# A change to a kernel

A Trainium2 kernel in raw Bass. Each change is traced through the code before it is run; then its result is given, and at the end why.

## The inputs

From the reference program:

~~~python
kernel_name = 'mk_sandwich_d1_jaxref_r8_205f3d'
~~~

The reference program's inputs, by name, type and shape:

~~~text
L0_attn_x: float32 [2, 1024, 128]
L0_attn_Wq: float32 [128, 128]
L0_attn_Wk: float32 [128, 128]
L0_attn_Wv: float32 [128, 256]
L0_attn_Wg: float32 [128, 256]
L0_attn_Wgk1: float32 [128, 16]
L0_attn_Wgk2: float32 [16, 128]
L0_attn_bgk2: float32 [128]
L0_attn_Wo: float32 [256, 128]
L0_attn_rms_w: float32 [64]
L0_ffn_wqkv: float32 [2, 128, 1536]
L0_ffn_q_scale: float32 [2, 64]
L0_ffn_k_scale: float32 [2, 64]
L0_ffn_wo: float32 [2, 512, 128]
L0_ffn_ln_g: float32 [2, 128]
L0_ffn_ln_b: float32 [2, 128]
L0_ffn_w1: float32 [2, 128, 682]
L0_ffn_b1: float32 [2, 682]
L0_ffn_w2: float32 [2, 341, 128]
L0_ffn_b2: float32 [2, 128]
~~~

## The kernel

This version passes the check below. Parts that the changes do not touch are left out, as marked.

~~~python
from contextlib import ExitStack
import concourse.bass as bass
from concourse import mybir
F32 = mybir.dt.float32
BF16 = mybir.dt.bfloat16
U32 = mybir.dt.uint32
ALU = mybir.AluOpType
ACT = mybir.ActivationFunctionType
AX = mybir.AxisListType
P = 128
EPS = 1e-5
LN2 = 0.6931471805599453
def wait(engine, semaphore, count):
    if isinstance(count, int) and count <= 0:
        return
    engine.wait_ge(semaphore, count)
def build_program(nc, x, Wq, Wk, Wv, Wg, Wgk1, Wgk2, bgk2, Wo, rms_w,
                  wqkv, q_scale, k_scale, wo, ln_g, ln_b, w1, b1, w2, b2,
                  square_consts, rotary_cos, rotary_sin, out):
    B, T, D = x.shape
    TILES_PER_BATCH = T // P
    NT = B * TILES_PER_BATCH
    NP = TILES_PER_BATCH
# ... lines 24 to 28 left out
    DEPTH, _, QKV = wqkv.shape
# ... lines 30 to 37 left out
    GROUP = 4
    assert B == 2 and D == P and 2 * CH == P and 2 * W == P
    ctx = ExitStack()
    with ctx:
# ... lines 42 to 57 left out
        scales = sb("scales", DEPTH * 2 * DH)
# ... lines 59 to 66 left out
        columns = sb("columns", 4 + 2 * DEPTH + DEPTH * 2 * NJ)
        bgk2_col, rms_col = columns[:, 0:1], columns[:, 1:2]
        eps_col, norm_bias_col = columns[:, 2:3], columns[:, 3:4]
        half_power = rstd_half[:, :]
        lng_col = [columns[:, 4 + l:5 + l] for l in range(DEPTH)]
        lnb_col = [columns[:, 4 + DEPTH + l:5 + DEPTH + l] for l in range(DEPTH)]
        B1_AT = 4 + 2 * DEPTH
        wqkv_sb = sb("wqkv_sb", DEPTH * QKV)
        wo_sb = sb("wo_sb", DEPTH * PAIRS * D)
        w1_sb = sb("w1_sb", DEPTH * 2 * HID)
        w2_sb = sb("w2_sb", DEPTH * NJ * D)
# ... lines 78 to 81 left out
        x_attn = sb("x_attn", NT * D)
        ping, pong = sb("ping", NT * D), sb("pong", NT * D)
        stream = [(ping, pong)[l % 2] for l in range(DEPTH + 1)]
        middle = sb("middle", (NT + 2) * D)
        z_t = sb("z_t", NT * P)
        def tile_of(buf, n):
            return buf[:, bass.ds(n * D, D)]
# ... lines 89 to 140 left out
        st_z = sb("st_z", 6)
        mv_z = sb("mv_z", 2)
        ln_z = sb("ln_z", 1)
        rstd_z = sb("rstd_z", 1)
        zn = sb("zn", 2 * P)
        st_o = sb("st_o", NT * 6)
        mv_o = sb("mv_o", NT * 2)
        rstd_o = sb("rstd_o", NT)
        var_o = sb("var_o", NT)
        shift_o = sb("shift_o", 2 * B)
        xo, res = x_in, stream[DEPTH - 1]
        d = sems("d_ident d_const d_masks d_x0 d_x1 d_x2 d_low d_qk d_vg d_out_w d_gcols d_rms d_qkv d_cols d_scales d_tab d_ffn d_even d_odd d_out")
        s = sems(
            "zero_state zero_scores zero_pool cast_consts col_consts w1t_done w1t_ready wgk_done wgk_ready wout_ready "
            "x_stats x_aggr x_ln x_rstd xn_ready xt_done xnt_ready vg_done proj_done v_ready "
            "gin_ready gexp_ready glog_ready gsig_ready gate_ready gk_done kabs_ready kexp_ready "
            "ksoft_ready gmin_ready logsig_ready cum_ready dlast_ready decq_ready deck_ready qg_ready kd_ready "
            "at_done half_done kdt_done atm_ready kdtok_ready kv_done u0_ready u1_ready s0_ready s1_ready intra_done go_done "
            "osq_ready oss_ready oln_ready or_ready og1_ready og2_ready ogt_done ogt_ready y_done y_stats y_aggr "
            "y_ln y_rstd yn_ready x1_ready f_stats f_aggr f_ln f_rstd xf_ready "
            "table_ready cos_ready xtr_done ht_ready qk_done rot_ready sq_ready ss_ready ssc_ready ssl_ready inv_ready "
            "add_ready qr_ready qkt_done qkt_ready v_done vcur_ready vlow_ready vup_ready sc_done max_ready sub_ready "
# ... lines 163 to 169 stand in the diff
        block = ctx.enter_context(nc.Block())
        def iterate(engine, step, first=-2, end=NT + 2, before={}):
            for k in range(first, end):
                if k in before:
                    before[k]()
                step(k, k % 2)
        def staged(fn, k, parity, lag, *args):
            n = k + lag
            if isinstance(n, int) and not 0 <= n < NT:
                return
            fn(n, (parity + lag) % 2, *args)
        def paired(fn, k, lag):
            if 0 <= k + lag < NP:
                fn(k + lag, (k + lag) % 2)
        def pair_of(buf, t):
            return buf[:, t * PW:(t + 1) * PW]
        HC = B * 2 * CH
        def head_at(b, h):
            return (b * 2 + h // 2) * CH
        def y_cols(t):
            return bank[0][:, PW:PW + B * D]
        FREE_PAIR, FREE_TILE = 4, 3
# ... lines 192 to 194 left out
        LAST = NT - 1
# ... lines 196 to 199 left out
        def added_bank(m, g, half):
            return 1 + half if (m, g) == (DEPTH - 1, NG - 1) else product_bank(g, half)
        def capped(count, most):
            return min(count, most) if isinstance(count, int) else count
        @block.sync
        def _(sp):
            xv = x_in[:, :].rearrange("p (n d) -> p n d", d=D)
            for b in range(B):
                sp.dma_start(xv[:, b, :], x[b, 0:P, :]).then_inc(d["d_x0"], 16)
            sp.dma_start(consts[:, 0:P], square_consts[:, 0:P]).then_inc(d["d_ident"], 16)
            sp.dma_start(wgk1_sb[:, :], Wgk1).then_inc(d["d_low"], 16)
            sp.dma_start(wgk2_sb[0:RANK, :], Wgk2).then_inc(d["d_low"], 16)
            sp.dma_start(columns[:, 0:1], bgk2.rearrange("(p a) -> p a", a=1)).then_inc(d["d_gcols"], 16)
            for b in range(B):
                sp.dma_start(xv[:, B + b, :], x[b, P:2 * P, :]).then_inc(d["d_x1"], 16)
            sp.dma_start(consts[:, P:4 * P], square_consts[:, P:4 * P]).then_inc(d["d_const"], 16)
            for b in range(B):
                sp.dma_start(xv[:, 2 * B + b:NT:B, :],
                             x[b, 2 * P:T, :].rearrange("(t p) d -> p t d", p=P)).then_inc(d["d_x2"], 16)
            sp.dma_start(wout_sb[:, :].rearrange("p (c n) -> p c n", c=2),
                         Wo.rearrange("(c p) n -> p c n", p=P)).then_inc(d["d_out_w"], 16)
            for h2 in range(P // GDV):
                sp.dma_start(columns[h2 * GDV:(h2 + 1) * GDV, 1:2],
                             rms_w.rearrange("(p a) -> p a", a=1)).then_inc(d["d_rms"], 16)
            sp.dma_start(consts[:, 4 * P:7 * P], square_consts[:, 4 * P:7 * P]).then_inc(d["d_masks"], 16)
            for l in range(DEPTH):
                for i, src in enumerate((q_scale, k_scale)):
                    sp.dma_start(scales[:, (l * 2 + i) * DH:(l * 2 + i + 1) * DH],
                                 src[l, :].partition_broadcast(P)).then_inc(d["d_scales"], 16)
            sp.dma_start(cos_base[:, :], rotary_cos).then_inc(d["d_tab"], 16)
            sp.dma_start(sin_base[:, :], rotary_sin).then_inc(d["d_tab"], 16)
            sp.dma_start(wqkv_sb[:, :].rearrange("p (l n) -> p l n", l=DEPTH),
                         wqkv.rearrange("l k n -> k l n")).then_inc(d["d_qkv"], 16)
            sp.dma_start(wo_sb[:, :].rearrange("p (l c n) -> p l c n", l=DEPTH, c=PAIRS),
                         wo.rearrange("l (c p) n -> p l c n", p=P)).then_inc(d["d_qkv"], 16)
            sp.dma_start(w1_sb[:, :].rearrange("p (l n) -> p l n", l=DEPTH),
                         w1.rearrange("l k n -> k l n")).then_inc(d["d_ffn"], 16)
            w2v = w2_sb[:, :].rearrange("p (l c n) -> p l c n", l=DEPTH, c=NJ)
            for l in range(DEPTH):
                sp.dma_start(w2v[:, l, 0:NJ - 1, :],
                             w2[l, 0:(NJ - 1) * P, :].rearrange("(c p) n -> p c n", p=P)).then_inc(d["d_ffn"], 16)
                sp.dma_start(w2v[0:ROWS[-1], l, NJ - 1, :], w2[l, (NJ - 1) * P:HID, :]).then_inc(d["d_ffn"], 16)
                sp.dma_start(w2v[ROWS[-1]:ROWS[-1] + 1, l, NJ - 1, :], b2[l:l + 1, :]).then_inc(d["d_ffn"], 16)
            with nc.allow_non_contiguous_dma(reason="per-partition columns of the small vectors"):
                sp.dma_start(columns[:, 4:4 + DEPTH], ln_g.rearrange("l p -> p l")).then_inc(d["d_cols"], 16)
                sp.dma_start(columns[:, 4 + DEPTH:4 + 2 * DEPTH],
                               ln_b.rearrange("l p -> p l")).then_inc(d["d_cols"], 16)
                for l in range(DEPTH):
                    for half in range(2):
                        at = B1_AT + (l * 2 + half) * NJ
                        sp.dma_start(columns[:, at:at + NJ - 1],
                                       b1[l, half * HID:half * HID + (NJ - 1) * P].rearrange("(j p) -> p j", p=P)
                                       ).then_inc(d["d_cols"], 16)
                        sp.dma_start(columns[0:ROWS[-1], at + NJ - 1:at + NJ],
                                       b1[l, half * HID + (NJ - 1) * P:(half + 1) * HID].rearrange("(p a) -> p a", a=1)
                                       ).then_inc(d["d_cols"], 16)
            for l in range(DEPTH):
                for n in range(NT):
                    N = NT * l + n
                    at = (n % 4) * D
                    sp.wait_ge(s["mid_ready"], N + 1)
                    wait(sp, s["zn_ready"], N - 3)
                    sp.dma_start(hcat[:, at:at + D // 2], middle[:, (n + 2) * D:(n + 2) * D + D // 2]
                                 ).then_inc(d[("d_even", "d_odd")[n % 2]], 16)
                    sp.dma_start(hcat[1:P, at + D // 2:at + D], middle[0:P - 1, (n + 2) * D + D // 2:(n + 3) * D]
                                 ).then_inc(d[("d_even", "d_odd")[n % 2]], 16)
# ... lines 266 to 279 stand in the diff
            pool.memset(v_mix[:, 0:2 * AH * VC], 0.0)
            pool.memset(middle[:, 0:2 * D], 0.0)
            for slot in range(2):
                at = (slot * NJ + NJ - 1) * GROUP * P
                pool.memset(hid[:, at:at + GROUP * P], 1.0)
            for b in range(B):
                ins = pool.memset(h_t[:, b * (T + 1):b * (T + 1) + 1], 0.0)
            ins.then_inc(s["zero_pool"], 1)
            pool.wait_ge(s["zero_pool"], 1)
            TB = TILES_PER_BATCH // 4
            def table_part(l, i, base_table, table, ready):
                c = slice(i * TB * 2 * DH, (i + 1) * TB * 2 * DH)
                sc_b = scales[:, l * 2 * DH:(l + 1) * 2 * DH].unsqueeze(1).to_broadcast([P, TB, 2 * DH])
                pool.tensor_tensor(table[:, c].rearrange("p (t c) -> p t c", c=2 * DH),
                                   base_table[:, c].rearrange("p (t c) -> p t c", c=2 * DH), sc_b, ALU.mult
                                   ).then_inc(s[ready], 1)
            def cos_part(l, i):
                table_part(l, i, cos_base, cos_t, "cos_ready")
            def sin_part(l, i):
                table_part(l, i, sin_base, sin_t, "table_ready")
            def first_cos_part():
                pool.wait_ge(d["d_tab"], 2 * 16)
                pool.wait_ge(d["d_scales"], 2 * DEPTH * 16)
                cos_part(0, 0)
            def decay_log(t, par):
# ... lines 305 to 307 left out
                pool.tensor_tensor(logsig[:, :], gk_min[:, :], gk_soft[:, :], ALU.subtract
                                   ).then_inc(s["logsig_ready"], 1)
            def normalise_x(t, par):
                wait(pool, s["x_rstd"], t + 1)
                wait(pool, s["xt_done"], t - 1)
                for b in range(B):
                    at = par * B + b
                    ins = pool.tensor_scalar(xn[:, at * P:(at + 1) * P], tile_of(x_in, t * B + b),
                                             mv_x[:, 2 * at:2 * at + 1], rstd_x[:, at:at + 1], ALU.subtract, ALU.mult)
                ins.then_inc(s["xn_ready"], 1)
            def decayed(o, u, par, c):
                pool.tensor_tensor(o.rearrange("p (b v) -> p b v", b=B), u[:, :].rearrange("p (b v) -> p b v", b=B),
                                   dlast[:, par * 2 * B + c:(par + 1) * 2 * B:2].unsqueeze(2).to_broadcast([P, B, GDV]),
                                   ALU.mult).then_inc(s[("s1_ready", "s0_ready")[c]], 1)
# ... lines 322 to 332 left out
            def gate_values(t, par):
                wait(pool, s["gsig_ready"], t + 1)
                wait(pool, s["og2_ready"], t - 1)
                c = slice(par * VW, (par + 1) * VW)
                pool.tensor_tensor(gate[:, c], gate_in[:, c], gate_sig[:, :], ALU.mult).then_inc(s["gate_ready"], 1)
            def gate_o(t, par):
# ... lines 339 to 341 left out
                c = slice(par * VW, (par + 1) * VW)
                pool.tensor_tensor(og2[:, c], og1[:, :], gate[:, c], ALU.mult).then_inc(s["og2_ready"], 1)
            def add_y(t, par):
                wait(pool, s["yn_ready"], t + 1)
                pool.tensor_tensor(pair_of(x_attn, t), pair_of(x_in, t), yn[:, par * PW:(par + 1) * PW], ALU.add
                                   ).then_inc(s["x1_ready"], 1)
            def normalise_f(t, par):
                wait(pool, s["f_rstd"], t + 1)
                for b in range(B):
                    at = par * B + b
                    ins = pool.tensor_scalar(tile_of(stream[0], t * B + b), tile_of(x_attn, t * B + b),
                                             mv_f[:, 2 * at:2 * at + 1], rstd_f[:, at:at + 1], ALU.subtract, ALU.mult)
                ins.then_inc(s["xf_ready"], 1)
            def gla_step(k, par):
# ... lines 356 to 361 left out
                if k < NP - 1:
# ... lines 363 to 365 left out
            for l in range(DEPTH):
                base = NT * l
                def rotate_add(n, par):
# ... lines 369 to 373 left out
                    pool.tensor_tensor(o, a, b[:, :, ::-1, :], ALU.add).then_inc(s["add_ready"], 1)
                def scale_qk(n, par):
# ... lines 376 to 379 left out
                    pool.tensor_tensor(a, a, inv[:, :].unsqueeze(2).to_broadcast([P, 2 * AH, DH]), ALU.mult
                                       ).then_inc(s["qr_ready"], 1)
                def mix_values(n, par):
# ... lines 383 to 386 left out
                    pool.tensor_scalar(v_mix[0:W, (n % 4) * W_:(n % 4 + 1) * W_], v_cur[0:W, par * W_:(par + 1) * W_],
                                       1.0, 0.0, ALU.mult, ALU.add).then_inc(s["vlow_ready"], 1)
                def keep_values(n, par):
# ... lines 390 to 395 left out
                    pool.tensor_scalar(v_mix[W:P, at:at + W_], v_cur[W:P, par * W_:(par + 1) * W_], 1.0, 0.0, ALU.mult, ALU.add
                                       ).then_inc(s["vup_ready"], 1)
                    wait(pool, s["vup_ready"], N + 1)
                def normalise_z(n, par):
# ... lines 400 to 402 left out
                    pool.tensor_scalar(zn[:, par * P:(par + 1) * P], hcat[:, n % 4 * P:(n % 4 + 1) * P], mv_z[:, 0:1],
                                       rstd_z[:, :], ALU.subtract, ALU.mult).then_inc(s["zn_ready"], 1)
# ... lines 405 to 467 left out
                parts = {}
                if l == 0:
                    parts = {4: lambda: cos_part(0, 2),
                             5: lambda: sin_part(0, 2), 8: lambda: cos_part(0, 3), 9: lambda: sin_part(0, 3)}
                iterate(pool, step, first=-1 if l else FREE_TILE, end=NT, before=parts)
                pool.wait_ge(s["half_ready"], 1)
                pool.wait_ge(s["vup_ready"], base + NT)
                for n in (NT - 3, NT - 2, NT - 1):
                    rstd_of_z(n)
                    normalise_z(n, n % 2)
                if l + 1 < DEPTH:
                    pool.wait_ge(s["rot_ready"], base + NT)
                    pool.wait_ge(s["vup_ready"], base + NT)
                    for i in range(4):
                        cos_part(l + 1, i)
                        sin_part(l + 1, i)
            pool.wait_ge(s["vup_ready"], DEPTH * NT)
            def rstd_of_out(t):
                pool.wait_ge(s["varo_ready"], t + 1)
                c = slice(t * B, (t + 1) * B)
                pool.tensor_tensor(rstd_o[:, c], var_o[:, c], half_power.to_broadcast([P, B]), ALU.pow
                                   ).then_inc(s["rstdo_ready"], 1)
# ... lines 490 to 505 stand in the diff
                return pe.matmul(o, w, m, start=start, stop=stop, skip_group_check=skip)
            b_xg, b_qk, b_vg = bank[0][:, 0:PW], bank[1], bank[2:4]
            def combine_gate_weights():
                pe.wait_ge(d["d_ident"], 16)
                pe.wait_ge(d["d_low"], 2 * 16)
                pe.transpose(b_xg[0:RANK, 0:P], wgk1_sb[:, :], ident).then_inc(s["w1t_done"], 1)
                pe.wait_ge(s["w1t_ready"], 1)
                mm(b_xg[:, P:2 * P], wgk1_t[0:RANK, :], wgk2_sb[0:RANK, :]).then_inc(s["wgk_done"], 1)
            def transpose_x(t, par):
                wait(pe, s["xn_ready"], t + 1)
                wait(pe, s["kabs_ready"], t)
                wait(pe, s["gmin_ready"], t)
                wait(pe, s["yn_ready"], t - 2)
                if t == 0:
                    pe.wait_ge(s["wgk_ready"], 1)
                for b in range(B):
                    at = (par * B + b) * P
                    ins = pe.transpose(b_xg[:, b * P:(b + 1) * P], xn[:, at:at + P], ident)
                ins.then_inc(s["xt_done"], 1)
            def project_gate(t, par):
                wait(pe, s["xnt_ready"], t + 1)
                wait(pe, s["kabs_ready"], t)
# ... lines 528 to 548 left out
            def intra_scores(t, par):
# ... lines 550 to 553 left out
                for hh in range(2):
                    wait(pe, s["at_done"], 2 * t + hh)
                    for b in range(B):
                        for hp in range(2):
                            h = 2 * hh + hp
                            r = slice(h * GDK, (h + 1) * GDK)
# ... lines 560 to 572 left out
            def key_values(t, par):
# ... lines 574 to 576 left out
                for b in range(B):
                    for h in range(GH):
                        for c in range(2):
                            r = slice(c * CH, (c + 1) * CH)
# ... lines 581 to 584 left out
            def intra_outputs(t, par):
# ... lines 586 to 589 left out
                for b in range(B):
                    for h in range(GH):
                        for c in range(2):
                            r = slice(c * CH, (c + 1) * CH)
# ... lines 594 to 598 left out
            def state_outputs(t, par):
# ... lines 600 to 602 left out
                for hh in range(2):
                    wait(pe, s["half_done"], t + hh)
                    for b in range(B):
                        for hp in range(2):
                            h = 2 * hh + hp
                            r = slice(h * GDK, (h + 1) * GDK)
# ... lines 609 to 619 left out
            def project_out(t, par):
                wait(pe, s["ogt_ready"], t + 1)
                wait(pe, s["kabs_ready"], min(t + 3, NP))
                wait(pe, s["gmin_ready"], min(t + 3, NP))
# ... lines 624 to 697 left out
            for l in range(DEPTH):
# ... lines 699 to 704 left out
                def transpose_in(n, par):
# ... lines 706 to 716 left out
                    pe.transpose(p_mix[:, 0:P], tile_of(stream[l], n), ident).then_inc(s["xtr_done"], 1)
# ... lines 718 to 742 left out
                def scores(n, par):
# ... lines 744 to 750 left out
                    for a in range(2):
                        r = slice(a * W, (a + 1) * W)
# ... lines 753 to 759 left out
                    for c in range(PAIRS):
                        own = (slot + INNER + c * P) // W
                        step = (prev + INNER + c * P) // W + 1 - own
                        for w in range(2):
                            for a in range(2):
                                r = slice(a * DH, (a + 1) * DH)
# ... lines 766 to 869 left out
                def attention_beside_last_pairs():
# ... lines 871 to 901 left out
                    pe.wait_ge(s["xnt_ready"], NP)
                    pe.wait_ge(s["kabs_ready"], NP)
                    pe.wait_ge(s["gmin_ready"], NP)
# ... lines 905 to 914 left out
                    pe.wait_ge(s["kd_ready"], NP)
                    pe.wait_ge(s["qg_ready"], NP)
                    pe.wait_ge(s["v_ready"], NP)
                    pe.wait_ge(s["gin_ready"], NP)
# ... lines 919 to 930 left out
                    pe.wait_ge(s["atm_ready"], NP)
                    pe.wait_ge(s["kdtok_ready"], NP)
                    pe.wait_ge(s["u0_ready"], NP)
                    pe.wait_ge(s["u1_ready"], NP)
                    transpose_qk(0, 0)
                    gla_transpose_o(7, 1)
                    pe.wait_ge(s["osq_ready"], NP)
                    pe.wait_ge(s["og1_ready"], NP)
                    pe.wait_ge(s["ogt_ready"], NP)
# ... lines 940 to 946 left out
                    pe.wait_ge(s["yn_ready"], NP)
# ... lines 948 to 987 left out
            feed_forward(DEPTH - 1, range(2, NG), {})
            products_by_block(DEPTH - 1)
        @block.scalar
        def _(act):
# ... lines 992 to 995 left out
            act.preload_act_table_set("natural_log_exp_and_others")
            b_xg, b_qk, b_vg = bank[0][:, 0:PW], bank[1], psum[:, 1024:2048]
            def scale_out_weights():
                act.wait_ge(d["d_out_w"], 16)
                act.wait_ge(d["d_rms"], 2 * 16)
                act.activation(wout_sb[:, :], wout_sb[:, :], ACT.Copy, scale=rms_col).then_inc(s["wout_ready"], 1)
            def ln_of_x(t, par):
                wait(act, s["x_aggr"], t + 1)
                wait(act, s["x_rstd"], t - 1)
                c = slice(par * B, (par + 1) * B)
                act.activation(ln_x[:, c], mv_x[:, 2 * par * B + 1:2 * (par + 1) * B:2], ACT.Ln, bias=eps_col
                               ).then_inc(s["x_ln"], 1)
            def rstd_of_x(t, par):
                wait(act, s["x_ln"], t + 1)
                wait(act, s["xn_ready"], t - 1)
                c = slice(par * B, (par + 1) * B)
                act.activation(rstd_x[:, c], ln_x[:, c], ACT.Exp, scale=-0.5).then_inc(s["x_rstd"], 1)
# ... lines 1013 to 1023 left out
            def gate_exp(t, par):
                wait(act, s["gin_ready"], t + 1)
                wait(act, s["gate_ready"], t)
                act.activation(gate_sig[:, :], gate_in[:, par * VW:(par + 1) * VW], ACT.Exp, scale=-1.0
                               ).then_inc(s["gexp_ready"], 1)
            def gate_ln(t, par):
                wait(act, s["gexp_ready"], t + 1)
                act.activation(gate_sig[:, :], gate_sig[:, :], ACT.Ln, bias=1.0).then_inc(s["glog_ready"], 1)
            def gate_sigmoid(t, par):
                wait(act, s["glog_ready"], t + 1)
                act.activation(gate_sig[:, :], gate_sig[:, :], ACT.Exp, scale=-1.0).then_inc(s["gsig_ready"], 1)
            def decay_abs(t, par):
# ... lines 1036 to 1039 left out
                act.activation(gk_soft[:, :], b_xg, ACT.Abs, bias=bgk2_col).then_inc(s["kabs_ready"], 1)
            def decay_exp(t, par):
                wait(act, s["kabs_ready"], t + 1)
                act.activation(gk_soft[:, :], gk_soft[:, :], ACT.Exp, scale=-1.0).then_inc(s["kexp_ready"], 1)
            def decay_ln(t, par):
                wait(act, s["kexp_ready"], t + 1)
                act.activation(gk_soft[:, :], gk_soft[:, :], ACT.Ln, bias=1.0).then_inc(s["ksoft_ready"], 1)
            def decay_of_k(t, par):
                wait(act, s["cum_ready"], t + 1)
                wait(act, s["kd_ready"], t)
                act.activation(dec_k[:, :], cum[:, :], ACT.Exp, scale=-GATE).then_inc(s["deck_ready"], 1)
            def decay_of_q(t, par):
                wait(act, s["cum_ready"], t + 1)
                wait(act, s["qg_ready"], t)
                act.activation(dec_q[:, :], cum[:, :], ACT.Exp, scale=GATE).then_inc(s["decq_ready"], 1)
            def decay_of_chunks(t, par):
                wait(act, s["cum_ready"], t + 1)
                wait(act, s["s0_ready"], t - 1)
                act.activation(dlast[:, par * 2 * B:(par + 1) * 2 * B], cum[:, CH - 1:PW:CH], ACT.Exp, scale=GATE
# ... lines 1059 to 1068 left out
            def ln_of_o(t, par):
                wait(act, s["oss_ready"], t + 1)
                act.activation(o_ln[:, :], o_ss[:, :], ACT.Ln, bias=eps_col, scale=1.0 / GDV).then_inc(s["oln_ready"], 1)
            def rstd_of_o(t, par):
                wait(act, s["oln_ready"], t + 1)
                wait(act, s["og1_ready"], t)
                act.activation(o_r[:, :], o_ln[:, :], ACT.Exp, scale=-0.5).then_inc(s["or_ready"], 1)
# ... lines 1076 to 1079 left out
            def ln_of_y(t, par):
                wait(act, s["y_aggr"], t + 1)
                wait(act, s["y_rstd"], t - 1)
                c = slice(par * B, (par + 1) * B)
                act.activation(ln_y[:, c], mv_y[:, 2 * par * B + 1:2 * (par + 1) * B:2], ACT.Ln, bias=eps_col
                               ).then_inc(s["y_ln"], 1)
            def rstd_of_y(t, par):
                wait(act, s["y_ln"], t + 1)
                wait(act, s["yn_ready"], t - 1)
                c = slice(par * B, (par + 1) * B)
                act.activation(rstd_y[:, c], ln_y[:, c], ACT.Exp, scale=-0.5).then_inc(s["y_rstd"], 1)
            def ln_of_f(t, par):
                wait(act, s["f_aggr"], t + 1)
                wait(act, s["f_rstd"], t - 1)
                c = slice(par * B, (par + 1) * B)
                act.activation(ln_f[:, c], mv_f[:, 2 * par * B + 1:2 * (par + 1) * B:2], ACT.Ln, bias=eps_col
                               ).then_inc(s["f_ln"], 1)
            def rstd_of_f(t, par):
                wait(act, s["f_ln"], t + 1)
                wait(act, s["xf_ready"], t - 1)
                c = slice(par * B, (par + 1) * B)
                act.activation(rstd_f[:, c], ln_f[:, c], ACT.Exp, scale=-0.5).then_inc(s["f_rstd"], 1)
# ... lines 1102 to 1127 left out
            def gelu_block(m, g, j):
# ... lines 1129 to 1131 left out
                act.activation(gelu[0:ROWS[j], (i % 2) * FB:(i % 2 + 1) * FB],
                               bank[block_banks(g * NJ + j)[1]][0:ROWS[j], :], ACT.Gelu, bias=b1_col(m, 1, j)
# ... lines 1134 to 1142 left out
            for l in range(DEPTH):
# ... lines 1144 to 1159 left out
                def ln_of_squares(n, par):
                    N = base + n
                    wait(act, s["ssc_ready"], N + 1)
                    act.activation(ss_ln[:, :], ssc[:, :], ACT.Ln, scale=float(2 ** 30)).then_inc(s["ssl_ready"], 1)
                def inverse_norms(n, par):
# ... lines 1165 to 1167 left out
                    act.activation(inv[:, :], ss_ln[:, :], ACT.Exp, scale=-0.5, bias=norm_bias_col
# ... lines 1169 to 1175 left out
                def exponentials(n, par, a):
# ... lines 1177 to 1179 left out
                    act.activation(p, p, ACT.Exp).then_inc(s["p_ready"], 1)
# ... lines 1181 to 1201 left out
                def ln_of_z(n, par):
                    N = base + n
                    wait(act, s["z_aggr"], N + 1)
                    act.activation(ln_z[:, :], mv_z[:, 1:2], ACT.Ln, bias=eps_col).then_inc(s["z_ln"], 1)
                def rstd_of_z(n, par):
# ... lines 1207 to 1209 left out
                    act.activation(rstd_z[:, :], ln_z[:, :], ACT.Exp, scale=-0.5).then_inc(s["z_rstd"], 1)
                def copy_z_t(n, par):
                    N = base + n
                    wait(act, s["zt_done"], N + 1)
                    act.activation(z_t[:, bass.ds(n * P, P)], p_mix[:, 3 * P:4 * P], ACT.Identity,
                                   bias=lnb_col[l], scale=lng_col[l]).then_inc(s["z_ready"], 1)
# ... lines 1216 to 1230 left out
                def drain():
# ... lines 1232 to 1247 left out
                    act.preload_act_table_set("gelu_and_others")
# ... lines 1249 to 1381 left out
                    rstd_of_z(0, 0)
                if l:
                    feed_forward(l - 1, range(2, NG), {(NG - 2, 1): (lambda: copy_h_t(0, 0),), (NG - 1, 0): (lambda: copy_h_t(1, 1),),
                                                       (NG - 1, 2): (lambda: squares(0, 0),)})
                    act.preload_act_table_set("natural_log_exp_and_others")
                    ln_of_squares(0, 0)
                    inverse_norms(0, 0)
                    squares(1, 1)
                    copy_qk_t(0, 0)
                    copy_h_t(2, 0)
                    ln_of_squares(1, 1)
                    inverse_norms(1, 1)
                    copy_v_cur(0, 0)
                    copy_h_t(3, 1)
                    exponentials(0, 0, 0)
                    exponentials(0, 0, 1)
                    copy_qk_t(1, 1)
                    copy_probs_t(0, 0)
                    squares(2, 0)
                    copy_v_cur(1, 1)
                else:
                    attention_beside_last_pairs()
# ... lines 1404 to 1416 stand in the diff
            dve.memset(norm_bias_col, 15 * LN2).then_inc(s["col_consts"], 1)
            dve.memset(half_power, -0.5).then_inc(s["half_ready"], 1)
            dve.memset(ss[:, 1:4 * AH:2], 1e-24).then_inc(s["ss_bound"], 1)
            dve.memset(state[:, 0:B * GDV], 0.0).then_inc(s["zero_state"], 1)
            dve.memset(a_t, 0.0).then_inc(s["zero_scores"], 1)
            b_xg, b_qk, b_vg = bank[0][:, 0:PW], bank[1], psum[:, 1024:2048]
            def stats(buf, st, t, par):
                for b in range(B):
                    at = par * B + b
                    ins = dve.bn_stats(st[:, 6 * at:6 * at + 6], buf[:, b * D:(b + 1) * D])
                return ins
            def aggregate(st, mv, par):
                for b in range(B):
                    at = par * B + b
                    ins = dve.bn_aggr(mv[:, 2 * at:2 * at + 2], st[:, 6 * at:6 * at + 6])
                return ins
            def stats_x(t, par):
                if t < 3:
                    dve.wait_ge(d[("d_x0", "d_x1", "d_x2")[t]], 16 * B)
                wait(dve, s["x_aggr"], t - 1)
                stats(pair_of(x_in, t), st_x, t, par).then_inc(s["x_stats"], 1)
            def aggregate_x(t, par):
# ... lines 1439 to 1441 left out
            def decay_min(t, par):
# ... lines 1443 to 1447 left out
                dve.tensor_scalar(gk_min[:, :], b_xg, bgk2_col, 0.0, ALU.add, ALU.min
                                  ).then_inc(s["gmin_ready"], 1)
            def decay_cumulate(t, par):
# ... lines 1451 to 1455 left out
                dve.tensor_tensor_scan(cum[:, :], keep, logsig[:, :], 0.0, ALU.mult, ALU.add
                                       ).then_inc(s["cum_ready"], 1)
            def decay_k(t, par):
# ... lines 1459 to 1462 left out
                dve.tensor_tensor(kd[:, par * PW:(par + 1) * PW], b_qk[:, PW:2 * PW], dec_k[:, :], ALU.mult
                                  ).then_inc(s["kd_ready"], 1)
            def decay_q(t, par):
# ... lines 1466 to 1468 left out
                dve.scalar_tensor_tensor(out=qg[:, par * PW:(par + 1) * PW], in0=b_qk[:, 0:PW], scalar=float(GDK) ** -0.5,
                                         in1=dec_q[:, :], op0=ALU.mult, op1=ALU.mult).then_inc(s["qg_ready"], 1)
# ... lines 1471 to 1478 left out
            def state_0(t, par):
# ... lines 1480 to 1485 left out
                dve.tensor_tensor(u_0[:, :], bank[5][:, HC:HC + B * GDV], state[:, at:at + B * GDV], ALU.add
                                  ).then_inc(s["u0_ready"], 1)
            def state_1(t, par):
# ... lines 1489 to 1491 left out
                dve.tensor_tensor(u_1[:, :], bank[4][:, HC:HC + B * GDV], state[:, at:at + B * GDV], ALU.add
# ... lines 1493 to 1500 left out
            def sum_o(t, par):
                wait(dve, s["osq_ready"], t + 1)
                wait(dve, s["oln_ready"], t)
                dve.tensor_reduce(o_ss[:, :], o_sq[:, :].rearrange("p (g v) -> p g v", v=GDV), AX.X, ALU.add
                                  ).then_inc(s["oss_ready"], 1)
            def scale_o(t, par):
                wait(dve, s["or_ready"], t + 1)
                wait(dve, s["og2_ready"], t)
                dve.tensor_tensor(og1[:, :].rearrange("p (g i v) -> p i g v", i=2, v=GDV),
                                  both(6, 0, HC).rearrange("p i (g v) -> p i g v", v=GDV),
                                  o_r[:, :].rearrange("p (i g) -> p i g", i=2).unsqueeze(3)
                                  .to_broadcast([P, 2, B * GH // 2, GDV]), ALU.mult).then_inc(s["og1_ready"], 1)
# ... lines 1513 to 1520 left out
            def normalise_y(t, par):
                wait(dve, s["y_rstd"], t + 1)
                wait(dve, s["x1_ready"], t - 1)
                for b in range(B):
                    at = par * B + b
                    ins = dve.tensor_scalar(yn[:, at * P:(at + 1) * P], y_cols(t)[:, b * D:(b + 1) * D], mv_y[:, 2 * at:2 * at + 1],
                                            rstd_y[:, at:at + 1], ALU.subtract, ALU.mult)
                ins.then_inc(s["yn_ready"], 1)
            def stats_f(t, par):
                wait(dve, s["x1_ready"], t + 1)
                wait(dve, s["f_aggr"], t - 1)
                stats(pair_of(x_attn, t), st_f, t, par).then_inc(s["f_stats"], 1)
# ... lines 1533 to 1547 left out
                paired(decay_q, k, 1)
                paired(decay_k, k, 1)
                paired(normalise_y, k, -1)
                paired(sum_o, k, 0)
                paired(stats_f, k, -1)
                paired(scale_o, k, 0)
                paired(aggregate_f, k, -1)
            def cast_consts():
                dve.wait_ge(d["d_ident"], 16)
                dve.wait_ge(d["d_masks"], 16)
                dve.tensor_copy(ident_bf[:, :], ident).then_inc(s["cast_consts"], 1)
                dve.tensor_copy(masks_bf[:, :], consts[:, 4 * P:7 * P]).then_inc(s["cast_consts"], 1)
            def copy_gate_weights():
                dve.wait_ge(s["w1t_done"], 1)
                dve.tensor_copy(wgk1_t[0:RANK, :], b_xg[0:RANK, 0:P]).then_inc(s["w1t_ready"], 1)
                dve.wait_ge(s["wgk_done"], 1)
                dve.tensor_copy(wgk_sb[:, :], b_xg[:, P:2 * P]).then_inc(s["wgk_ready"], 1)
            iterate(dve, gla_step, first=-3, end=FREE_PAIR, before={-2: copy_gate_weights, 2: cast_consts})
            def add_ffn(m, g, half):
                G = m * NG + g
                n0 = g * GROUP + 2 * half
                dve.wait_ge(s["h2_done"], 2 * G + half + 1)
                dve.tensor_tensor(stream[m + 1][:, n0 * D:(n0 + 2) * D],
# ... lines 1571 to 1589 stand in the diff
                    ins = dve.tensor_scalar(tile_of(xo, n), tile_of(stream[DEPTH], n), mv_o[:, 2 * n:2 * n + 1],
# ... lines 1591 to 1613 stand in the diff
                if j == 0:
                    wait(dve, s["h2_done"], 2 * (m * NG + g - 1))
                at = (((m * NG + g) % 2) * NJ + j) * FB
                dve.scalar_tensor_tensor(out=hid[0:ROWS[j], at:at + FB],
                                         in0=bank[block_banks(g * NJ + j)[0]][0:ROWS[j], :], scalar=b1_col(m, 0, j),
                                         in1=gelu[0:ROWS[j], (i % 2) * FB:(i % 2 + 1) * FB],
                                         op0=ALU.add, op1=ALU.mult).then_inc(s["hid_ready"], 1)
            def feed_forward(m, groups, beside):
                for g in groups:
                    for j in range(NJ):
                        for fn in beside.get((g, j), ()):
                            fn()
                        gated_block(m, g, j)
                        if g and j > 0:
                            add_ffn(m, g - 1, j - 1)
            dve.wait_ge(d["d_cols"], 10 * 16)
            dve.wait_ge(s["zero_pool"], 1)
            for l in range(DEPTH):
                base = NT * l
                def rotate(n, par):
                    N = base + n
                    if n % (NT // 4) == 0:
                        dve.wait_ge(s["table_ready"], 4 * l + n // (NT // 4) + 1)
# ... lines 1637 to 1639 left out
                    for table, o in ((cos_t, rot1), (sin_t, rot2)):
                        tab = table[:, (n // B) * 2 * DH:(n // B + 1) * 2 * DH].rearrange("p (i e) -> p i e", i=2)
                        ins = dve.tensor_tensor(o[:, :].rearrange("p (i h e) -> p i h e", i=2, e=DH), x,
                                                tab.unsqueeze(2).to_broadcast([P, 2, AH, DH]), ALU.mult)
                    ins.then_inc(s["rot_ready"], 1)
                def sum_squares(n, par):
# ... lines 1646 to 1648 left out
                    dve.tensor_reduce(ss[:, 0:4 * AH:2], sq[:, :].rearrange("p (h e) -> p h e", e=DH), AX.X, ALU.add
# ... lines 1650 to 1666 left out
                def subtract_max(n, par, a):
# ... lines 1668 to 1670 left out
                    dve.tensor_tensor(heads_of(probs, a, par * AH * P), heads_of(p_sc, a),
                                      neg_max[:, a * PAIRS:(a + 1) * PAIRS].unsqueeze(2).to_broadcast([P, PAIRS, P]), ALU.add
# ... lines 1673 to 1682 left out
                def normalise_o(n, par):
# ... lines 1684 to 1686 left out
                    dve.tensor_tensor(o_n[:, :].rearrange("p (c a e) -> p a c e", a=2, e=DH), weighed(0, DH),
                                      row_rec[:, :].rearrange("p (a c) -> p a c", a=2).unsqueeze(3)
                                      .to_broadcast([P, 2, PAIRS, DH]), ALU.mult).then_inc(s["on_ready"], 1)
                def add_attention(n, par):
                    N = base + n
                    wait(dve, s["wo_done"], N + 1)
                    dve.tensor_tensor(middle[:, bass.ds((n + 2) * D, D)], p_mix[:, P:2 * P], tile_of(stream[l], n),
                                      ALU.add).then_inc(s["mid_ready"], 1)
# ... lines 1695 to 1717 left out
                def variance_z(n, par):
# ... lines 1719 to 1721 left out
                    dve.tensor_scalar(ln_z[:, :], mv_z[:, 1:2], EPS, None, ALU.add).then_inc(s["z_ln"], 1)
# ... lines 1723 to 1756 left out
                def attention_beside_last_pairs():
# ... lines 1758 to 1821 left out
                    dve.wait_ge(s["gate_ready"], NP)
                    dve.wait_ge(s["kv_done"], NP)
# ... lines 1824 to 1841 left out
                    dve.wait_ge(s["go_done"], NP)
                    dve.wait_ge(s["vg_done"], NP)
# ... lines 1844 to 1849 left out
                    subtract_max(2, 0, 0)
                    normalise_o(1, 1)
                    row_max(2, 0, 1)
                    subtract_max(2, 0, 1)
                    rotate(4, 0)
                    stats_z(0, 0)
                    aggregate_z(0, 0)
                    add_attention(1, 1)
                    sum_squares(4, 0)
                    row_reciprocals(2, 0)
                    bound_squares(4, 0)
                if l:
                    feed_forward(l - 1, range(2, NG), {(NG - 1, 0): (lambda: rotate(0, 0),),
                                                       (NG - 1, 2): (lambda: sum_squares(0, 0), lambda: bound_squares(0, 0))})
                    rotate(1, 1)
                    add_ffn(l - 1, NG - 1, 0)
                    add_ffn(l - 1, NG - 1, 1)
                    sum_squares(1, 1)
                    bound_squares(1, 1)
                else:
                    attention_beside_last_pairs()
                iterate(dve, attn_step, first=0 if l else FREE_TILE, end=NT - 2)
                drain()
# ... lines 1873 to 1879 stand in the diff
    import numpy as np
    i = np.arange(128)
    ident = (i[:, None] == i[None, :])
    q = i[:, None] % 64
    k = i[None, :] % 64
    second = i[None, :] >= 64
    low = np.float32(-1e30)
    mask_b = np.where(np.where(second, k <= q, k >= q), np.float32(0), low)
    mask_a = np.where(np.where(second, k >= q, k <= q), np.float32(0), low)
    mask_a0 = np.where(~second & (k <= q), np.float32(0), low)
    causal = i[:, None] % 64 <= i[None, :] % 64
    keep = np.broadcast_to(i[None, :] % 64 != 0, (128, 128))
    return np.concatenate([np.asarray(a, np.float32) for a in
                           (ident, causal, keep, keep, mask_a, mask_b, mask_a0)], axis=1)
def rotary_tables(n, dh, window, qk_scale):
    import numpy as np
    half = np.arange(0, dh, 2, dtype=np.float32)
    freq = (np.float32(1.0) / np.power(np.float32(10000.0), half / np.float32(dh))).astype(np.float32)
    t = np.arange(n, dtype=np.float32)
    f = (t[:, None] * freq[None, :]).astype(np.float32).astype(np.float64)
    f = np.concatenate([f, f], axis=-1)
    base = ((half + np.float32(0.4 * dh)) / np.float32(1.4 * dh)).astype(np.float64)
    power = (t - n // 2).astype(np.float64) / (window // 2)
# ... lines 1903 to 1929 left out
~~~

## The check

Each version is built for the chip and then run in the instruction-level simulator with its race detector on. The run must end, and the outputs must be finite and agree with the reference within bounds. A version can fail by a data race, a semaphore race, a deadlock, NaN or inf, wrong values, a read of memory that it has not written, or a refusal by the build. The simulator fills memory that was never written with NaN and refuses most reads of bytes that still belong to an earlier tile.

## Change 1, to the kernel above

~~~diff
--- before.py
+++ after.py
@@ -163,7 +163,8 @@
             "p_ready pt0_done pt1_done pt0_ready pt1_ready pv_done rec_ready on_ready ot_done ot_ready wo_done mid_ready "
             "z_stats z_aggr z_ln z_rstd half_ready ss_bound zn_ready zt_done z_ready "
             "h1_done gelu_ready hid_ready h2_done ffn_ready sto_ready mvo_ready "
-            "varo_ready rstdo_ready xo_ready shifto_ready centred xo_act_ready res_ready last_res_ready")
+            "varo_ready rstdo_ready lno_ready rstdo_act_ready xo_ready xo_pool_ready shifto_ready centred xo_act_ready "
+            "res_ready last_res_ready")
         def h_cols(n):
             at = (n % B) * (T + 1) + (n // B) * P
             return h_t[:, at:at + P]
@@ -266,14 +267,13 @@
                     sp.dma_start(hcat[0:1, at + D // 2:at + D], middle[P - 1:P, n * D + D // 2:(n + 1) * D]
                                  ).then_inc(d[("d_even", "d_odd")[n % 2]], 16)
             ov = res[:, :].rearrange("p (n d) -> p n d", d=D)
-            for t in range(NP):
-                if t < NP - 1:
-                    sp.wait_ge(s["res_ready"], t + 1)
-                else:
-                    sp.wait_ge(s["last_res_ready"], 1)
+            for t in range(NP - 1):
+                sp.wait_ge(s["res_ready"], t + 1)
                 sp.dma_start(out[:, t * P:(t + 1) * P, :].rearrange("b p d -> p b d"),
                              ov[:, t * B:(t + 1) * B, :]).then_inc(d["d_out"], 16)
-            sp.wait_ge(d["d_out"], 16 * NP)
+            sp.wait_ge(s["last_res_ready"], 1)
+            sp.dma_start(out[0, LAST // B * P:(LAST // B + 1) * P, :], ov[:, LAST - 1, :]).then_inc(d["d_out"], 16)
+            sp.wait_ge(d["d_out"], 16 * (NP + 1))
         @block.gpsimd
         def _(pool):
             pool.memset(v_cur[:, :].rearrange("p (h e) -> p h e", e=VC)[:, :, DH:VC], 1.0)
@@ -490,16 +490,27 @@
             def add_out(t):
                 pool.wait_ge(s["xo_ready"], t + 1)
                 pool.tensor_tensor(pair_of(res, t), pair_of(xo, t), pair_of(x_attn, t), ALU.add).then_inc(s["res_ready"], 1)
-            def add_act_out(t):
-                pool.wait_ge(s["xo_act_ready"], t - (NP - 4))
-                pool.tensor_tensor(pair_of(res, t), pair_of(xo, t), pair_of(x_attn, t), ALU.add).then_inc(s["res_ready"], 1)
+            def add_act_out(n, count):
+                pool.wait_ge(s["xo_act_ready"], count)
+                return pool.tensor_tensor(tile_of(res, n), tile_of(xo, n), tile_of(x_attn, n), ALU.add)
+            def normalise_late(t):
+                pool.wait_ge(s["rstdo_act_ready"], 1)
+                for n in (t * B, t * B + 1):
+                    ins = pool.tensor_scalar(tile_of(xo, n), tile_of(stream[DEPTH], n), mv_o[:, 2 * n:2 * n + 1],
+                                             rstd_o[:, n:n + 1], ALU.subtract, ALU.mult)
+                ins.then_inc(s["xo_pool_ready"], 1)
             rstd_of_out(0)
-            for t in range(1, NP - 2):
+            for t in range(1, NP - 3):
                 rstd_of_out(t)
                 add_out(t - 1)
-            for t in (NP - 2, NP - 1):
-                rstd_of_out(t)
-                add_act_out(t - 1)
+            add_act_out((NP - 4) * B, 1)
+            add_act_out((NP - 4) * B + 1, 2).then_inc(s["res_ready"], 1)
+            normalise_late(NP - 3)
+            pool.wait_ge(s["xo_pool_ready"], 1)
+            pool.tensor_tensor(pair_of(res, NP - 3), pair_of(xo, NP - 3), pair_of(x_attn, NP - 3), ALU.add
+                               ).then_inc(s["res_ready"], 1)
+            add_act_out((NP - 2) * B, 3)
+            add_act_out((NP - 2) * B + 1, 4).then_inc(s["res_ready"], 1)
         @block.tensor
         def _(pe):
             def mm(o, w, m, start=True, stop=True, skip=False):
@@ -1404,13 +1415,27 @@
                 iterate(act, attn_step, first=1 if l else FREE_TILE, end=NT - 2)
                 drain()
             feed_forward(DEPTH - 1, range(2, NG), {})
-            for t in (NP - 3, NP - 2):
-                act.wait_ge(s["shifto_ready"], t - (NP - 4))
+            act.preload_act_table_set("natural_log_exp_and_others")
+            def rstd_of_out(t):
+                act.wait_ge(s["mvo_ready"], (t + 1) * B)
+                c = slice(t * B, (t + 1) * B)
+                act.activation(var_o[:, c], mv_o[:, 2 * t * B + 1:2 * (t + 1) * B:2], ACT.Ln, bias=eps_col
+                               ).then_inc(s["lno_ready"], 1)
+                act.wait_ge(s["lno_ready"], t - (NP - 4))
+                act.activation(rstd_o[:, c], var_o[:, c], ACT.Exp, scale=-0.5).then_inc(s["rstdo_act_ready"], 1)
+            def normalise_out(t, at):
+                act.wait_ge(s["shifto_ready"], at + 1)
                 for n in (t * B, t * B + 1):
-                    i = n - (NP - 3) * B
-                    ins = act.activation(tile_of(xo, n), tile_of(stream[DEPTH], n), ACT.Identity,
-                                         bias=shift_o[:, i:i + 1], scale=rstd_o[:, n:n + 1])
-                ins.then_inc(s["xo_act_ready"], 1)
+                    i = at * B + n % B
+                    act.activation(tile_of(xo, n), tile_of(stream[DEPTH], n), ACT.Identity,
+                                   bias=shift_o[:, i:i + 1], scale=rstd_o[:, n:n + 1]).then_inc(s["xo_act_ready"], 1)
+            normalise_out(NP - 4, 0)
+            rstd_of_out(NP - 3)
+            rstd_of_out(NP - 2)
+            normalise_out(NP - 2, 1)
+            rstd_of_out(NP - 1)
+            act.wait_ge(s["last_res_ready"], 2)
+            act.dma_start(out[1, LAST // B * P:(LAST // B + 1) * P, :], tile_of(res, LAST)).then_inc(d["d_out"], 16)
         @block.vector
         def _(dve):
             dve.memset(eps_col, EPS).then_inc(s["col_consts"], 1)
@@ -1571,19 +1596,22 @@
                                   bank[added_bank(m, g, half)][:, half * 2 * D:(half + 1) * 2 * D],
                                   middle[:, (n0 + 2) * D:(n0 + 4) * D], ALU.add).then_inc(s["ffn_ready"], 1)
                 if m == DEPTH - 1:
+                    if n0 == NT - 2:
+                        shift_of_out(NP - 2)
                     dve.wait_ge(s["ffn_ready"], 2 * G + half + 1)
                     for n in (n0, n0 + 1):
                         dve.bn_stats(st_o[:, 6 * n:6 * n + 6], tile_of(stream[m + 1], n)).then_inc(s["sto_ready"], 1)
-                    if n0 == NT - 4:
-                        shift_of_out(NP - 3)
+                    if n0 == NT - 6:
+                        shift_of_out(NP - 4)
                     for n in (n0, n0 + 1):
                         dve.wait_ge(s["sto_ready"], n + 1)
                         dve.bn_aggr(mv_o[:, 2 * n:2 * n + 2], st_o[:, 6 * n:6 * n + 6]).then_inc(s["mvo_ready"], 1)
-                    dve.wait_ge(s["mvo_ready"], n0 + 2)
-                    dve.tensor_scalar(var_o[:, n0:n0 + 2], mv_o[:, 2 * n0 + 1:2 * n0 + 4:2], EPS, None, ALU.add
-                                      ).then_inc(s["varo_ready"], 1)
-                    if 0 < n0 < NT - 4:
-                        normalise_out(n0 // B - 1)
+                    if n0 < NT - 6:
+                        dve.wait_ge(s["mvo_ready"], n0 + 2)
+                        dve.tensor_scalar(var_o[:, n0:n0 + 2], mv_o[:, 2 * n0 + 1:2 * n0 + 4:2], EPS, None, ALU.add
+                                          ).then_inc(s["varo_ready"], 1)
+                        if n0 > 0:
+                            normalise_out(n0 // B - 1)
             def normalise_out(t):
                 dve.wait_ge(s["rstdo_ready"], t + 1)
                 for n in (t * B, t * B + 1):
@@ -1591,23 +1619,26 @@
                                             rstd_o[:, n:n + 1], ALU.subtract, ALU.mult)
                 ins.then_inc(s["xo_ready"], 1)
             def shift_of_out(t):
-                dve.wait_ge(s["rstdo_ready"], t + 1)
+                if t == NP - 4:
+                    dve.wait_ge(s["rstdo_ready"], t + 1)
+                else:
+                    dve.wait_ge(s["rstdo_act_ready"], 2)
                 c = slice(t * B, (t + 1) * B)
-                at = (t - (NP - 3)) * B
+                at = B if t == NP - 2 else 0
                 dve.scalar_tensor_tensor(out=shift_o[:, at:at + B], in0=mv_o[:, 2 * t * B:2 * (t + 1) * B:2], scalar=-1.0,
                                          in1=rstd_o[:, c], op0=ALU.mult, op1=ALU.mult).then_inc(s["shifto_ready"], 1)
             def centre_out(t):
+                dve.wait_ge(s["mvo_ready"], NT)
                 for n in (t * B, t * B + 1):
                     ins = dve.tensor_scalar(tile_of(xo, n), tile_of(stream[DEPTH], n), mv_o[:, 2 * n:2 * n + 1], None,
                                             ALU.subtract)
                 ins.then_inc(s["centred"], 1)
             def scale_and_add_out(t):
-                dve.wait_ge(s["rstdo_ready"], t + 1)
+                dve.wait_ge(s["rstdo_act_ready"], 3)
                 dve.wait_ge(s["centred"], 1)
                 for n in (t * B, t * B + 1):
-                    ins = dve.scalar_tensor_tensor(out=tile_of(res, n), in0=tile_of(xo, n), scalar=rstd_o[:, n:n + 1],
-                                                   in1=tile_of(x_attn, n), op0=ALU.mult, op1=ALU.add)
-                ins.then_inc(s["last_res_ready"], 1)
+                    dve.scalar_tensor_tensor(out=tile_of(res, n), in0=tile_of(xo, n), scalar=rstd_o[:, n:n + 1],
+                                             in1=tile_of(x_attn, n), op0=ALU.mult, op1=ALU.add).then_inc(s["last_res_ready"], 1)
             def gated_block(m, g, j):
                 i = (m * NG + g) * NJ + j
                 dve.wait_ge(s["gelu_ready"], i + 1)
@@ -1873,7 +1904,6 @@
             feed_forward(DEPTH - 1, range(2, NG), {})
             add_ffn(DEPTH - 1, NG - 1, 0)
             add_ffn(DEPTH - 1, NG - 1, 1)
-            shift_of_out(NP - 2)
             centre_out(NP - 1)
             scale_and_add_out(NP - 1)
 def square_constants():
~~~

### Trace

1. Hunks in order.
- Semaphores: adds `lno_ready`, `rstdo_act_ready`, `xo_pool_ready`.
- SP: stores pairs 0..NP-2 on `res_ready`, stores tile LAST-1 on `last_res_ready` ≥ 1, final wait `16 * (NP + 1)`.
- Pool: `add_act_out` per tile, new `normalise_late`, shorter `rstd_of_out` loop; touches `xo`, `res`, `rstd_o`, `mv_o`.
- ACT: table reload, Ln/Exp into `var_o`, `rstd_o`, per-tile `xo_act_ready`, a store of tile LAST.
- DVE `add_ffn`: moves the `shift_of_out` calls, limits `varo_ready` and `normalise_out` to `n0 < NT - 6`.
- DVE `shift_of_out`, `centre_out`, `scale_and_add_out`: new waits, new `shift_o` offset, per-tile `last_res_ready`.
- DVE tail: drops `shift_of_out(NP - 2)`.

2. Numbers. `gla_transpose_o(7, 1)` stands among the waits for NP, which suggests NP = 8; then NT = 16, LAST = 15. NG is left out; `n0 = g * GROUP + 2 * half` covering 16 tiles gives NG = 4, with n0 = 0, 2, …, 14 and pair t = n0/2.

3. DVE counts in the last layer. `n0 < 10` holds for n0 = 0, 2, 4, 6, 8, so `varo_ready` reaches 5 (pairs 0..4). `normalise_out` runs for n0 = 2, 4, 6, 8 with t = 0..3, waiting `rstdo_ready` ≥ 1..4, so `xo_ready` reaches 4. At n0 = 10, `shift_of_out(4)` waits `rstdo_ready` ≥ 5. At n0 = 14, `shift_of_out(6)` waits `rstdo_act_ready` ≥ 2. `mvo_ready` reaches 16.

4. Pool supply. `rstd_of_out(0)`, then `range(1, 5)`: t = 1..4 waits `varo_ready` ≥ 2..5, and `add_out(0..3)` waits `xo_ready` ≥ 1..4. Is there a cycle? At n0 = 8 DVE raises `varo_ready` to 5 and then waits `rstdo_ready` ≥ 4, given by pool t = 3 after `add_out(1)`, which needs `xo_ready` 2 from n0 = 4. Pool t = 4 follows `add_out(2)`, fed at n0 = 6, so `rstdo_ready` 5 arrives for n0 = 10. Supplies 5 and 4 match the demands.

5. ACT tail against DVE. `normalise_out(4, 0)` waits `shifto_ready` ≥ 1, given at n0 = 10. Does DVE still need ACT at that point? `add_ffn(m, 2, 1)` runs inside `feed_forward` at g = 3, j = 2. It follows `gated_block(m, 3, 2)`, which waited for its gelu. ACT finishes `feed_forward` before the tail. Its last gelu blocks wait on lines left out (1129 to 1131). With NJ = 3, which `j - 1` as a half index implies, block (3, 2) is the last, so DVE needs no further gelu.

6. `rstd_of_out(5)` on ACT waits `mvo_ready` ≥ 12 (n0 = 10, after the shift), then `lno_ready` ≥ 5 − 4 = 1. For t = 6: `mvo_ready` ≥ 14 (n0 = 12), `lno_ready` ≥ 2. For t = 7: 16 and 3. Each Exp waits for its own Ln, and ACT is the only incrementer. At n0 = 14 DVE waits `rstdo_act_ready` ≥ 2, which needs only n0 = 12 work. ACT then takes `shifto_ready` ≥ 2 for `normalise_out(6, 1)` and goes on to `rstd_of_out(7)`. `scale_and_add_out(7)` waits for 3. No wait points forward into its own chain.

7. `var_o`, `rstd_o` writers. DVE writes `var_o` columns 0..9, ACT 10..15. Pool writes `rstd_o` 0..9, ACT 10..15. The ranges are disjoint. Exp(−0.5·Ln(var + eps)) equals the pow form. `eps_col` is written by the first DVE memset, before `mvo_ready` is raised, and ACT uses it in earlier Ln calls; ACT's wait on `col_consts` is left out. The Trainium skill, "ScalarE: Activation LUTs", warns that a function missing from the active set gives wrong results silently; `preload_act_table_set("natural_log_exp_and_others")` holds both, and identity is a filler in every set.

8. `shift_o`. t = 4 writes columns 0:2, t = 6 writes 2:4. ACT reads `i = at * B + n % B`: 0, 1 for tiles 8, 9 and 2, 3 for tiles 12, 13. DVE reads `mv_o` pair 4 after `mvo_ready` ≥ 10 at n0 = 8. For pair 6 the dropped wait on `mvo_ready` leaves a same-engine read after write; `rstdo_act_ready` ≥ 2 closes it, since ACT had waited `mvo_ready` ≥ 14. ACT's `scale=rstd_o[:, 12:13]` is its own write, ordered through DVE's wait and `shifto_ready` ≥ 2. `stream[DEPTH]` tiles 8, 9, 12, 13 are covered by `ffn_ready`, `sto_ready`, `mvo_ready` in chain.

9. `normalise_late(5)` waits `rstdo_act_ready` ≥ 1, which implies `mvo_ready` ≥ 12, so `mv_o`, `rstd_o` and stream tiles 10, 11 are written. All operands are SBUF, and the form equals `normalise_x`. `xo_pool_ready` rides on the second instruction only; does it cover tile 10? The Trainium skill, "GPSIMD Engine Reference", says core k serves its own 16 partitions and starts the next instruction after finishing its share, so the second completion follows the first on every core.

10. Write after read on `res = stream[DEPTH - 1]` and on `xo = x_in`. In the last layer `res` was read by `transpose_in` and `add_attention`; every write to `res` follows `h2_done` of that layer through `ffn_ready`. Whether `h2_done` follows the last tile's attention rests on `z_ready` waits left out; each pair's product needs that tile's `mid_ready` by dataflow. `x_in` readers ended in the first phase. `10 * 16` on `d_cols` is 2 + 4·DEPTH, so DEPTH = 2 and `res` is `pong`, `stream[2]` is `ping`; no alias.

11. `res_ready` and SP. Increments: 4 from `add_out`, the 5th with tile 9, the 6th for pair 5, the 7th with tile 13. SP waits 1..7 for t = 0..6, each mapping to its pair. `xo_act_ready` 1, 2, 3, 4 map to tiles 8, 9, 12, 13, matching the counts passed. Pool is the sole incrementer of `res_ready`.

12. Last pair. `centre_out(7)` now waits `mvo_ready` ≥ 16, replacing the removed variance wait. `last_res_ready` 1 is tile 14, 2 is tile 15. `ov[:, 14, :]` goes to `out[0, 896:1024, :]` (14 % 2 = 0, `LAST // B` = 7), tile 15 to `out[1, 896:1024, :]`. Both are [128, 128].

13. `d_out`. SP issues 7 + 1 stores, ACT one: 9 × 16 = 144 = `16 * (NP + 1)`. Two queues increment one semaphore, but the only wait is for the full total, which the Trainium skill, "DMA: Bandwidth & Descriptors", gives as the value meaning all data landed; that page also lists ACT as an HWDGE issuer. ACT's increment is needed to reach 144, so it precedes the wait's passing. DRAM destinations are disjoint.

14. Semaphore count grows by three, from roughly 130. The removed `shift_of_out(NP - 2)` carried a wait on `rstdo_ready`, whose role `rstdo_act_ready` now fills.

15. Weighing. Every count balances, no cycle appears, and each new read has an ordered writer. The riskiest new access is DVE's read of `mv_o` pair 6 in `shift_of_out(6)`, closed by `dve.wait_ge(s["rstdo_act_ready"], 2)`; next is the shared `d_out`, closed by the wait for 144. The version is expected to pass.

Verdict before the run: it passes the check (chance of passing: 82 in 100).

### Result

The version passed the check. It also gave the right result on a Trainium2 chip.

## Why change 1 passed

A near version failed with a data race:

~~~text
RaceCondition: Single-core race (core 0)
READ(mv_o) without proper synchronization with prior op WRITE(mv_o) which is DVE instruction #710, but this READ is only synchronized with DVE instructions through #709.
Prior Instruction I-9022 : DVE BNStatsAggregate wait:S[sto_ready]>=15 out=[dt.float32@mv_o_set+28:[[32, 128], [1, 2]]] in=[dt.float32@st_o_set+84:[[96, 128], [1, 6]]]  update:S[mvo_ready]++1
[cut]
~~~

From that version to this one:

~~~diff
--- before.py
+++ after.py
@@ -1629,4 +1629,5 @@
                                          in1=rstd_o[:, c], op0=ALU.mult, op1=ALU.mult).then_inc(s["shifto_ready"], 1)
             def centre_out(t):
+                dve.wait_ge(s["mvo_ready"], NT)
                 for n in (t * B, t * B + 1):
                     ins = dve.tensor_scalar(tile_of(xo, n), tile_of(stream[DEPTH], n), mv_o[:, 2 * n:2 * n + 1], None,
~~~

The rule that decides the case is that a DVE read of data an earlier DVE instruction wrote needs a semaphore wait that covers the write, directly or through another engine, or an explicit drain between the two. The message, read with the diff, shows the check enforcing it. The Trainium skill, "VectorE: DVE Perf Modes", reports that a per-partition scalar read by the next DVE op without a semaphore came back stale on trn2; it also reports that one DVE op in between removed the stale read, and the check reported this race although the aggregate of tile 15 stands in between.

The tightest place is `centre_out(NP - 1)`. In the passing kernel, `dve.wait_ge(s["mvo_ready"], n0 + 2)` ran for every pair and reached 16 at n0 = 14, before `centre_out`. The change puts that wait under `if n0 < NT - 6:`, so the `bn_aggr` writes for tiles 14 and 15 are followed directly by `tensor_scalar` reads of `mv_o[:, 2 * n:2 * n + 1]`. The added `dve.wait_ge(s["mvo_ready"], NT)` keeps it right.

The near version lacks that line. Its message names I-9022, the aggregate that waits `sto_ready` ≥ 15 and writes `mv_o` at offset 28, which is 2 × 14: tile 14. The reader is cut from the message, but the two versions differ only in the wait at the head of `centre_out`, and its first `tensor_scalar` reads column 28. The version with the wait also gave the right result on the chip.

The trace in hindsight. The forecast was right. Step 12 decided it: it saw that `mvo_ready` ≥ 16 in `centre_out` replaces the removed variance wait. Step 15 ranked `shift_of_out(6)` as the riskiest access; the near version's run puts the exposed place at `centre_out`, tile 14. Step 14 is false in "roughly 130": the two lists hold 147 names (20 and 127), and 150 after the change. Steps 2 and 5 inferred NP = 8, NG = 4 and NJ = 3; steps 5, 7 and 10 rested on left-out waits. The pass settles those doubts for the check, and the shared `d_out` with the ACT store was accepted.

To carry over. When a change moves a block under a narrower condition, list the waits that move with it, and check every later same-engine read of the data they covered on the trips that now skip them. On DVE such a read needs a semaphore wait that covers the write, either its own or one passed on through another engine, as in `shift_of_out(NP - 2)`, or an explicit drain between the two.
